# A change to a kernel

A Trainium2 kernel in Tile for eight cores. Each change is traced through the code before it is run; then its result is given, and at the end why.

## The inputs

From the reference program:

~~~python
kernel_name = 'mk_adaln_ffn_d1_seqx_r4_6d815f'
~~~

The reference program's inputs, by name, type and shape, before any split over the cores:

~~~text
x: bfloat16 [64, 64, 256]
cond_512: bfloat16 [64, 128]
L0_cond_down_project: bfloat16 [256, 64]
L0_cond_down_gamma: bfloat16 [128, 64]
L0_cond_down_beta: bfloat16 [128, 64]
L0_cond_up_project: bfloat16 [64, 256]
L0_cond_up_gamma: bfloat16 [128, 256]
L0_cond_up_beta: bfloat16 [128, 256]
L0_ffn_attn_norm_w: bfloat16 [256]
L0_ffn_ffn_norm_w: bfloat16 [256]
L0_ffn_qkv_w: bfloat16 [256, 1536]
L0_ffn_qkv_b: bfloat16 [1536]
L0_ffn_proj_w: bfloat16 [1024, 256]
L0_ffn_proj_b: bfloat16 [256]
L0_ffn_attn_sink: bfloat16 [16]
L0_ffn_gate_w: bfloat16 [256, 32]
L0_ffn_gate_b: bfloat16 [32]
L0_ffn_W_up: bfloat16 [32, 256, 512]
L0_ffn_W_down: bfloat16 [32, 256, 256]
~~~

## The kernel

This version passes the check below.

~~~python
import numpy as np
import concourse.bass as bass
from concourse import mybir
from concourse.libnrt import PhysicalAddress, get_dma_mask_from_physical, logical_to_physical_core_id
BF = mybir.dt.bfloat16
F16 = mybir.dt.float16
F32 = mybir.dt.float32
AF = mybir.ActivationFunctionType
ALU = mybir.AluOpType
AX = mybir.AxisListType
def input_shard_spec():
    ax = ("core_a", "core_b", "hbm")
    return {"x": (ax, None, None), "cond_512": (ax, None)}
def const_tables():
    pos = np.arange(64, dtype=np.float32) / 32.0
    inv = (1.0 / 150000.0 ** (np.arange(0, 64, 2, dtype=np.float32) / 64.0)).astype(np.float32)
    f = inv[:, None] * pos[None, :]
    cos = np.repeat(np.cos(f), 2, axis=0)
    sin = np.repeat(np.sin(f), 2, axis=0)
    cos = np.concatenate([cos, cos], 0)
    sin = np.concatenate([sin, sin], 0)
    rope = np.stack([cos, sin, cos / 8, sin / 8, sin / 8, -cos / 8], 1)
    ident = np.eye(128, dtype=np.float32)
    q = np.arange(128) % 64
    mask = np.where(np.arange(64)[None, :] > q[:, None], -1e30, 0.0).astype(np.float32)
    tri = (np.arange(128)[:, None] < np.arange(32)[None, :]).astype(np.float32)
    ev = np.arange(128, dtype=np.float32)[:, None]
    iota = np.broadcast_to(np.arange(128, dtype=np.float32)[None, :], (128, 128))
    return np.concatenate([ident, rope.reshape(128, 384), mask, tri, ev, iota], 1).astype(np.float32)
def bc(ap, axis, n):
    a = ap.unsqueeze(axis)
    shp = list(a.shape)
    shp[axis] = n
    return a.to_broadcast(shp)
def kernel(tc, ins, outs):
    nc = tc.nc
    E = 32
    x, cond = ins["x"], ins["cond_512"]
    L = {k[3:]: v for k, v in ins.items() if k.startswith("L0_")}
    import contextlib
    with contextlib.ExitStack() as st:
        wp = st.enter_context(tc.sbuf_pool(name="wp", bufs=1))
        bp = st.enter_context(tc.sbuf_pool(name="bp", bufs=1))
        sp = st.enter_context(tc.sbuf_pool(name="sp", bufs=2))
        pp = st.enter_context(tc.psum_pool(name="pp", bufs=3))
        cur = [0]
        nc.scalar.preload_act_table_set("natural_log_exp_and_others") if hasattr(nc.scalar, "preload_act_table_set") else nc.preload_act_table_set("natural_log_exp_and_others")
        def bank(dt=F32, shape=(128, 512), g=None):
            return pp.tile(list(shape), dt, name=f"bk{cur[0] if g is None else g}")
        def W(shape, dt, name):
            return wp.tile(list(shape), dt, name=name)
        pid = nc.partition_id()
        x_sb = bp.tile([128, 4, 256], BF, name="x_sb")
        cond_sb = W([8, 128], BF, "cond_sb")
        ctab = W([128, 737], F32, "ctab")
        dgb = W([128, 2, 64], BF, "dgb")
        ugb = W([128, 2, 256], BF, "ugb")
        pd = W([128, 2, 64], BF, "pd")
        pu = W([128, 256], BF, "pu")
        wq = W([128, 2, 512], BF, "wq")
        wqs = bp.tile([128, 4096], BF, name="yT")
        wqv = wqs[:, 0:2048].rearrange("p (k n) -> p k n", k=2)
        qbv = W([1, 256], BF, "qbv")
        wo = W([128, 8, 256], BF, "wo")
        wg = W([128, 2, 32], BF, "wg")
        gb = W([1, 32], BF, "gb")
        wup = W([128, E, 2, 512], BF, "wup")
        wdn = W([128, E, 2, 256], BF, "wdn")
        tabs = nc.inline_tensor(const_tables(), name="ctabs")
        qkvb = L["ffn_qkv_b"]
        vr = W([24, 64], BF, "vr")
        nr = W([6, 128], BF, "nr")
        srow = W([1, 16], BF, "srow")
        nc.sync.dma_start(out=x_sb[:], in_=x[:, :, :].flatten().rearrange("(i p d) -> p i d", p=128, d=256))
        nc.scalar.dma_start(out=cond_sb[:], in_=cond[:, :])
        nc.sync.dma_start(out=ctab[:, 0:128], in_=tabs[:, 0:128])
        nc.sync.dma_start(out=ctab[:, 128:737], in_=tabs[:, 128:737])
        nc.scalar.dma_start(out=dgb[:, 0, :], in_=L["cond_down_gamma"][:, :])
        nc.scalar.dma_start(out=dgb[:, 1, :], in_=L["cond_down_beta"][:, :])
        nc.scalar.dma_start(out=pd[:], in_=L["cond_down_project"][:, :].rearrange("(k p) h -> p k h", p=128))
        nc.sync.dma_start(out=ugb[:, 0, :], in_=L["cond_up_gamma"][:, :])
        nc.sync.dma_start(out=ugb[:, 1, :], in_=L["cond_up_beta"][:, :])
        nc.sync.dma_start(out=pu[0:64, :], in_=L["cond_up_project"][:, :])
        nc.sync.dma_start(out=pu[64:128, :], in_=L["cond_up_project"][:, :])
        nc.sync.dma_start(out=wqv, in_=L["ffn_qkv_w"][:, 0:1024].rearrange("(k p) n -> p k n", p=128))
        nc.sync.dma_start(out=wq[:], in_=L["ffn_qkv_w"][:, 1024:1536].rearrange("(k p) n -> p k n", p=128))
        nc.gpsimd.dma_start(out=nr[0:2, :], in_=L["ffn_attn_norm_w"][:].rearrange("(k p) -> k p", p=128))
        nc.gpsimd.dma_start(out=nr[2:4, :], in_=L["ffn_ffn_norm_w"][:].rearrange("(k p) -> k p", p=128))
        nc.gpsimd.dma_start(out=nr[4:6, :], in_=L["ffn_proj_b"][:].rearrange("(k p) -> k p", p=128))
        nc.gpsimd.dma_start(out=vr[:], in_=qkvb[:].rearrange("(r d) -> r d", d=64))
        nc.gpsimd.dma_start(out=srow[:], in_=L["ffn_attn_sink"][:].unsqueeze(0))
        nc.gpsimd.dma_start(out=qbv[:], in_=qkvb[1280:1536].unsqueeze(0))
        nc.gpsimd.dma_start(out=gb[:], in_=L["ffn_gate_b"][:].unsqueeze(0))
        wov = L["ffn_proj_w"][:, :].rearrange("(g h r d) n -> h d g r n", g=2, h=2, r=4)
        for hh in range(2):
            for g in range(2):
                nc.sync.dma_start(out=wo[hh * 64:hh * 64 + 64, g * 4:g * 4 + 4, :], in_=wov[hh][:, g])
        nc.sync.dma_start(out=wg[:], in_=L["ffn_gate_w"][:, :].rearrange("(k p) n -> p k n", p=128))
        for e in range(0, E, 4):
            nc.sync.dma_start(out=wup[:, e:e + 4].rearrange("p e k n -> p (e k) n"),
                              in_=L["ffn_W_up"][e:e + 4].rearrange("e (k p) n -> p (e k) n", p=128))
            nc.sync.dma_start(out=wdn[:, e:e + 4].rearrange("p e k n -> p (e k) n"),
                              in_=L["ffn_W_down"][e:e + 4].rearrange("e (k p) n -> p (e k) n", p=128))
        idb = W([128, 128], BF, "idb")
        idh = W([128, 128], F16, "idh")
        rope = W([128, 6, 64], F16, "rope")
        maskt = W([128, 64], BF, "maskt")
        ones = W([128, 128], BF, "ones")
        nc.vector.tensor_copy(idb[:], ctab[:, 0:128])
        nc.gpsimd.tensor_copy(idh[:], ctab[:, 0:128])
        nc.gpsimd.tensor_copy(rope[:].rearrange("p a b -> p (a b)"), ctab[:, 128:512])
        nc.gpsimd.tensor_copy(maskt[:], ctab[:, 512:576])
        nc.vector.memset(ones[:], 1.0)
        S0, S1, N1 = 20, 28, 112
        trib = W([32, 32], BF, "trib")
        nc.gpsimd.tensor_copy(trib[:], ctab[0:32, 576:608])
        iop = W([32, N1], F32, "iop")
        nc.gpsimd.tensor_scalar(iop[:], ctab[0:32, 609:609 + N1], 1.0, None, op0=ALU.add)
        evb = W([32, 1], BF, "evb")
        nc.gpsimd.tensor_copy(evb[:], ctab[0:32, 608:609])
        tvb = W([32, 4], BF, "tvb")
        for i in range(4):
            nc.gpsimd.memset(tvb[:, i:i + 1], float(i))
        onesf = W([128, 128], F32, "onesf")
        nc.vector.memset(onesf[:], 1.0)
        nhalf = W([128, 1], F32, "nhalf")
        nc.vector.memset(nhalf[:], -0.5)
        vrr = W([24, 64], BF, "vrr")
        v2_ = vr[:].rearrange("p (j t) -> p t j", t=2)
        r2_ = vrr[:].rearrange("p (j t) -> p t j", t=2)
        nc.gpsimd.tensor_scalar(r2_[:, 0], v2_[:, 1], -1.0, None, op0=ALU.mult)
        nc.gpsimd.tensor_copy(r2_[:, 1], v2_[:, 0])
        wkr = W([128, 2, 256], BF, "wkr")
        for k in range(2):
            src = wq[:, k, 0:256].rearrange("p (j t) -> p t j", t=2)
            dst = wkr[:, k, :].rearrange("p (j t) -> p t j", t=2)
            nc.gpsimd.tensor_scalar(dst[:, 0], src[:, 1], -1.0, None, op0=ALU.mult)
            nc.gpsimd.tensor_copy(dst[:, 1], src[:, 0])
        wqp = W([128, 2, 8, 128], BF, "wqp")
        for k in range(2):
            for g in range(2):
                nc.vector.tensor_copy(wqp[:, k, g * 4:g * 4 + 4, :].rearrange("p r (h d) -> p r h d", h=2),
                                      wqv[:, k, g * 512:g * 512 + 512].rearrange("p (h r d) -> p r h d", h=2, r=4))
        condT = W([128, 8], BF, "condT")
        t = bank(BF, (128, 1024))
        nc.tensor.transpose(t[:, 0:8], cond_sb[:], idb[0:8, 0:8])
        nc.vector.tensor_copy(condT[:], t[:, 0:8])
        xT = W([128, 2, 512], BF, "xT")
        t = bank(BF, (128, 1024))
        for k in range(2):
            for i in range(4):
                nc.tensor.transpose(t[:, k * 512 + i * 128:k * 512 + i * 128 + 128], x_sb[:, i, k * 128:k * 128 + 128], idb[:])
        nc.scalar.copy(xT[:].rearrange("p k t -> p (k t)"), t[:])
        cdx = sp.tile([128, 8, 64], BF, name=f"ab{cur[0]}", bufs=2)
        nc.vector.tensor_copy(cdx[:], bc(condT[:], 2, 64))
        wd = sp.tile([128, 2, 8, 64], BF, name=f"pT{cur[0]}", bufs=1)
        dbb = sp.tile([128, 8, 64], BF, name=f"kt{cur[0]}", bufs=2)
        for hb in range(2):
            t = bank()
            t4 = t[:].rearrange("p (b two h) -> p b two h", b=4, two=2)
            for b in range(4):
                bb = hb * 4 + b
                nc.tensor.matmul(t[:, b * 128:b * 128 + 128], condT[:, bb:bb + 1].to_broadcast([128, 128]),
                                 dgb[:].rearrange("p a h -> p (a h)"), start=True, stop=True)
            nc.vector.tensor_tensor(wd[:, :, hb * 4:hb * 4 + 4, :], bc(pd[:], 2, 4), bc(t4[:, :, 0, :], 1, 2), op=ALU.mult)
            nc.scalar.copy(dbb[:, hb * 4:hb * 4 + 4, :], t4[:, :, 1, :])
        act = W([128, 4, 64], BF, "act")
        t = bank()
        for i in range(4):
            for par in range(2):
                b = 2 * i + par
                o = t[par * 64:par * 64 + 64, i * 64:i * 64 + 64]
                for n, lhs in enumerate([wd[:, 0, b, :], wd[:, 1, b, :], dbb[:, b, :], dbb[:, b, :]]):
                    nc.tensor.matmul(o, lhs, xT[:, n % 2, b * 64:b * 64 + 64], start=(n == 0), stop=(n == 3))
        nc.scalar.activation(act[:].rearrange("p i t -> p (i t)"), t[:, 0:256], AF.Relu)
        h0 = bp.tile([128, 2, 512], F32, name="h0")
        wu = sp.tile([128, 4, 256], BF, name="p20", bufs=1)
        ubb = sp.tile([128, 4, 256], BF, name="p21", bufs=1)
        for i in range(4):
            t = bank()
            nc.tensor.matmul(t[:], cdx[:, 2 * i:2 * i + 2, :].rearrange("p a h -> p (a h)"),
                             ugb[:].rearrange("p a h -> p (a h)"), start=True, stop=True)
            nc.vector.tensor_tensor(wu[:, i, :], pu[:], t[:, 0:256], op=ALU.mult)
            nc.scalar.copy(ubb[:, i, :], t[:, 256:512])
        for par in range(2):
            t = bank()
            t4 = t[:].rearrange("p (d i q) -> p d i q", d=2, i=4)
            ph = slice(par * 64, par * 64 + 64)
            for d in range(2):
                nc.tensor.matmul(t4[:, d], idb[:], xT[:, d, :].rearrange("p (i a q) -> p a i q", a=2, q=64)[:, par],
                                 start=(d == 0), stop=False, skip_group_check=True)
            for d in range(2):
                for i in range(4):
                    for lhs in (wu, ubb):
                        nc.tensor.matmul(t4[:, d, i, :], lhs[ph, i, d * 128:d * 128 + 128],
                                         act[ph, i, :], start=False, stop=True, skip_group_check=True)
            for d in range(2):
                o = h0[:, d, :].rearrange("p (i a q) -> p a i q", a=2, q=64)[:, par]
                if par == 0:
                    nc.scalar.copy(o, t4[:, d])
                else:
                    nc.vector.tensor_copy(o, t4[:, d])
        vec = W([128, 26], F32, "vec")
        t = bank(BF, (128, 1024))
        for hh in range(2):
            nc.tensor.transpose(t[hh * 64:hh * 64 + 64, 0:24], vr[:], idb[0:24, 0:24])
            nc.tensor.transpose(t[hh * 64:hh * 64 + 64, 24:48], vrr[:], idb[0:24, 0:24])
        nc.tensor.transpose(t[:, 48:54], nr[:], idb[0:6, 0:6])
        t2 = bank()
        for hh in range(2):
            nc.tensor.matmul(t2[hh * 64:hh * 64 + 64, 0:16], ones[0:1, 0:64], srow[:], start=True, stop=True)
        for hh in range(2):
            hs = slice(hh * 64, hh * 64 + 64)
            nc.vector.tensor_copy(vec[hs, 0:8].rearrange("p (g r) -> p g r", g=2),
                                  t[hs, 0:16].rearrange("p (g h r) -> p h g r", g=2, h=2)[:, hh])
            nc.vector.tensor_copy(vec[hs, 8:10], t[hs, 16 + hh:20:2])
            nc.vector.tensor_copy(vec[hs, 10:12], t[hs, 40 + hh:44:2])
            nc.vector.tensor_copy(vec[hs, 18:26].rearrange("p (g r) -> p g r", g=2),
                                  t2[hs, 0:16].rearrange("p (g h r) -> p h g r", g=2, h=2)[:, hh])
        nc.vector.tensor_copy(vec[:, 12:18], t[:, 48:54])
        qbf = vec[:, 0:8]
        kbf = [vec[:, 8:10], vec[:, 10:12]]
        nwf = vec[:, 12:16].rearrange("p (a k) -> p a k", a=2)
        pbf = vec[:, 16:18]
        sinkf = vec[:, 18:26]
        epsc = W([128, 1], F32, "epsc")
        nc.gpsimd.memset(epsc[:], 1e-5)
        rst = {}
        def rms_a(src, g, fast=True):
            cur[0] = g
            ts = slice(g * 256, g * 256 + 256)
            sq = sp.tile([128, 2, 256], BF, name=f"sq{g}", bufs=1)
            nc.scalar.activation(sq[:], src[:, :, ts], AF.Square, scale=1.0 / 16)
            t = bank()
            if fast:
                for k in range(2):
                    nc.tensor.matmul(t[:, 0:256], ones[:], sq[:, k, :], start=(k == 0), stop=(k == 1))
                rb = sp.tile([128, 256], F32, name=f"dg{g}", bufs=1)
                nc.scalar.activation(rb[:], t[:, 0:256], AF.Ln, bias=epsc[:])
                nc.scalar.activation(rb[:], rb[:], AF.Exp, scale=-0.5)
                rst[g] = rb
                return
            for j in range(2):
                for k in range(2):
                    nc.tensor.matmul(t[:, 256 + j:257 + j], sq[:, k, j * 128:j * 128 + 128], ones[:, 0:1], start=(k == 0), stop=(k == 1))
            rs = sp.tile([128, 2], F32, name=f"rs{g}", bufs=1)
            nc.vector.tensor_scalar(rs[:], t[:, 256:258], 1e-5, None, op0=ALU.add)
            nc.gpsimd.tensor_tensor(rs[:], rs[:], nhalf[:].to_broadcast([128, 2]), op=ALU.pow)
            rst[g] = rs
        def rms_b(src, out, wsel, g, fast=True):
            cur[0] = g
            ts = slice(g * 256, g * 256 + 256)
            if fast:
                rb = rst[g]
            else:
                dg = sp.tile([128, 256], F32, name=f"dg{g}", bufs=1)
                for j in range(2):
                    nc.vector.tensor_scalar(dg[:, j * 128:j * 128 + 128], ctab[:, 0:128], rst[g][:, j:j + 1], None, op0=ALU.mult)
                rb = bank()
                for j in range(2):
                    nc.tensor.matmul(rb[:, j * 128:j * 128 + 128], onesf[:], dg[:, j * 128:j * 128 + 128], start=True, stop=True)
            for k in range(2):
                nc.vector.scalar_tensor_tensor(out[:, k, ts], src[:, k, ts], nwf[:, wsel, k:k + 1], rb[:, 0:256], op0=ALU.mult, op1=ALU.mult)
        hT = bp.tile([128, 2, 512], F16, name="hT")
        h2 = bp.tile([128, 2, 512], F16, name="h2")
        v_sb = W([128, 4, 256], F16, "v_sb")
        kr = W([128, 2, 2, 512], F16, "kr")
        qr = bp.tile([128, 8, 2, 512], F16, name="big")
        yT = bp.tile([128, 4096], F16, name="yT")[:].rearrange("p (c t) -> p c t", c=8)
        x2 = h0
        kst, qst = {}, {}
        def k_mm(g, gp):
            cur[0] = g
            ts = slice(g * 256, g * 256 + 256)
            ab = sp.tile([128, 2, 256], F16, name=f"ab{g}", bufs=2)
            t = bank()
            for w in range(2):
                for k in range(2):
                    lhs = wq[:, k, gp * 128:gp * 128 + 128] if w == 0 else wkr[:, k, gp * 128:gp * 128 + 128]
                    nc.tensor.matmul(t[:, w * 256:w * 256 + 256], lhs, hT[:, k, ts], start=(k == 0), stop=(k == 1))
            for w in range(2):
                nc.scalar.activation(ab[:, w, :], t[:, w * 256:w * 256 + 256], AF.Identity, bias=kbf[w][:, gp:gp + 1])
            kst[g, gp] = ab
        def k_rope(g, gp):
            ts = slice(g * 256, g * 256 + 256)
            ab = kst[g, gp]
            for s in range(2):
                tt = sp.tile([128, 2, 256], F16, name=f"kt{g}", bufs=2)
                nc.vector.tensor_tensor(tt[:].rearrange("p w (b t) -> p w b t", b=4), ab[:].rearrange("p w (b t) -> p w b t", b=4),
                                        bc(rope[:, 2 + 2 * s:4 + 2 * s, :], 2, 4), op=ALU.mult)
                nc.vector.tensor_tensor(kr[:, gp, s, ts], tt[:, 0, :], tt[:, 1, :], op=ALU.add)
        def q_mm(g, c0):
            cur[0] = g
            ts = slice(g * 256, g * 256 + 256)
            t = bank()
            qa = qst[g, c0] = sp.tile([128, 2, 256], F16, name=f"qa{g}", bufs=2 + 2 * g)
            for c in (c0, c0 + 1):
                for k in range(2):
                    nc.tensor.matmul(t[:, (c - c0) * 256:(c - c0) * 256 + 256], wqp[:, k, c, :], hT[:, k, ts], start=(k == 0), stop=(k == 1))
            for c in (c0, c0 + 1):
                nc.scalar.activation(qa[:, c - c0, :], t[:, (c - c0) * 256:(c - c0) * 256 + 256], AF.Identity, bias=qbf[:, c:c + 1])
        def q_rope(g, c0):
            ts = slice(g * 256, g * 256 + 256)
            qa = qst[g, c0]
            for c in (c0, c0 + 1):
                nc.vector.tensor_tensor(qr[:, c, :, ts].rearrange("p s (b t) -> p s b t", b=4),
                                        bc(qa[:, c - c0, :].rearrange("p (b t) -> p b t", b=4), 1, 2),
                                        bc(rope[:, 0:2, :], 2, 4), op=ALU.mult)
        def vpart(g):
            cur[0] = g
            t = bank()
            for i in (2 * g, 2 * g + 1):
                o = t[:, (i % 2) * 256:(i % 2) * 256 + 256]
                for k in range(2):
                    nc.tensor.matmul(o, hT[:, k, i * 128:i * 128 + 128], wq[:, k, 256:512], start=(k == 0), stop=False)
                nc.tensor.matmul(o, ones[0:1, :], qbv[:], start=False, stop=True)
            nc.scalar.copy(v_sb[:, 2 * g:2 * g + 2, :], t[:].rearrange("p (i n) -> p i n", i=2))
        p2s = {}
        sst = {}
        def qk(b):
            cur[0] = b // 4
            if b % 2 == 0:
                p2s[b // 2] = sp.tile([128, 8, 2, 64], F16, name=f"p2{cur[0]}", bufs=1)
            S = bank(F32, (128, 8, 64))
            nc.tensor.matmul(S[:].rearrange("p c k -> p (c k)"), idb[:], bc(maskt[:], 1, 8), start=True, stop=False, skip_group_check=True)
            for c in range(8):
                for s in range(2):
                    for hh in range(2):
                        hs = slice(hh * 64, hh * 64 + 64)
                        nc.tensor.matmul(S[hs, c, :], qr[hs, c, s, b * 64:b * 64 + 64], kr[hs, c // 4, s, b * 64:b * 64 + 64],
                                         start=False, stop=True, skip_group_check=True)
            sst[b] = dict(S=S)
        def smax(*bs):
            for b in bs:
                cur[0] = b // 4
                mx = sst[b]["mx"] = sp.tile([128, 8], F32, name=f"mx{cur[0]}", bufs=3)
                nc.vector.tensor_reduce(mx[:], sst[b]["S"][:], axis=AX.X, op=ALU.max)
            for b in bs:
                mx = sst[b]["mx"]
                nc.vector.tensor_tensor(mx[:], mx[:], sinkf, op=ALU.max)
        def sexp(*bs):
            for b in bs:
                cur[0] = b // 4
                mx = sst[b]["mx"]
                dd = sp.tile([128, 512], F32, name=f"dd{cur[0]}", bufs=2)
                nc.vector.tensor_tensor(dd[:].rearrange("p (c k) -> p c k", c=8), sst[b]["S"][:], bc(mx[:], 2, 64), op=ALU.subtract)
                es = sst[b]["es"] = sp.tile([128, 8], F32, name=f"es{cur[0]}", bufs=2)
                nc.gpsimd.tensor_tensor(es[:], sinkf, mx[:], op=ALU.subtract)
                pe = sst[b]["pe"] = sp.tile([128, 8, 64], F16, name=f"pe{cur[0]}", bufs=2)
                nc.scalar.activation(pe[:].rearrange("p c k -> p (c k)"), dd[:], AF.Exp)
                nc.scalar.activation(es[:], es[:], AF.Exp)
        def snorm(*bs, split=False):
            sms = []
            for b in bs:
                cur[0] = b // 4
                sm = sp.tile([128, 8], F32, name=f"sm{cur[0]}", bufs=2)
                nc.vector.tensor_reduce(sm[:], sst[b]["pe"][:], axis=AX.X, op=ALU.add)
                sms.append(sm)
            for b, sm in zip(bs, sms):
                nc.vector.tensor_tensor(sm[:], sm[:], sst[b]["es"][:], op=ALU.add)
            for b, sm in zip(bs, sms):
                nc.vector.reciprocal(sm[:], sm[:])
            for b, sm in zip(bs, sms):
                eng = nc.vector if split and b % 2 else nc.gpsimd
                eng.tensor_tensor(p2s[b // 2][:, :, b % 2, :], sst[b]["pe"][:], bc(sm[:], 2, 64), op=ALU.mult)
        pTs = {}
        def turnp(i):
            cur[0] = i // 2
            p2 = p2s[i]
            pT = pTs[i] = sp.tile([128, 8, 128], F16, name=f"pT{cur[0]}", bufs=1)
            t = bank(F16, (128, 1024))
            for c in range(8):
                nc.tensor.transpose(t[:, c * 128:c * 128 + 128], p2[:, c].rearrange("p a k -> p (a k)"), idh[:])
            for gp in range(2):
                nc.scalar.copy(pT[:, gp * 4:gp * 4 + 4].rearrange("p c t -> p (c t)"), t[:, gp * 512:gp * 512 + 512])
        def attend(i):
            cur[0] = i // 2
            pT = pTs[i]
            for par in range(2):
                yp = bank()
                y4 = yp[:].rearrange("p (g r q) -> p g r q", g=2, r=4)
                ps = slice(par * 64, par * 64 + 64)
                for gp in range(2):
                    for hh in range(2):
                        nc.tensor.matmul(y4[hh * 64:hh * 64 + 64, gp], v_sb[ps, i, (2 * gp + hh) * 64:(2 * gp + hh) * 64 + 64],
                                         pT[ps, gp * 4:gp * 4 + 4, hh * 64:hh * 64 + 64], start=True, stop=True, skip_group_check=True)
                b = 2 * i + par
                nc.scalar.copy(yT[:, :, b * 64:b * 64 + 64], yp[:].rearrange("p (c q) -> p c q", c=8))
        ya = pp.tile([128, 4, 256], F32, name="ya", bufs=1)
        msk = W([128, 4, 32], BF, "msk")
        cw = W([128, 4, 32], BF, "cw")
        cT = W([32, 512], BF, "cT")
        acb = W([32, 4], BF, "acb")
        slot = W([32, 6], F32, "slot")
        sel0 = W([32, 2, S0], BF, "sel0")
        sel1 = W([32, 4, N1], BF, "sel1")
        csel = W([128, S0 + N1], F32, "csel")
        lst = W([1, 2 * (S0 + N1) + 8], mybir.dt.int32, "lst")
        L1 = 2 * S0
        pst = {}
        def proj_mm(i):
            g = i // 2
            cur[0] = g
            if i % 2 == 0:
                pst[g] = bank()
            t = pst[g]
            for d in range(2):
                o = t[:, d * 256 + (i % 2) * 128:d * 256 + (i % 2) * 128 + 128]
                for c in range(8):
                    nc.tensor.matmul(o, wo[:, c, d * 128:d * 128 + 128], yT[:, c, i * 128:i * 128 + 128], start=(c == 0), stop=(c == 7))
        def proj_x2(g):
            ts = slice(g * 256, g * 256 + 256)
            t = pst[g]
            for d in range(2):
                nc.vector.scalar_tensor_tensor(x2[:, d, ts], t[:, d * 256:d * 256 + 256], pbf[:, d:d + 1], h0[:, d, ts], op0=ALU.add, op1=ALU.add)
        def residual(g):
            for i in (2 * g, 2 * g + 1):
                for d in range(2):
                    o = ya[:, i, d * 128:d * 128 + 128]
                    nc.tensor.matmul(o, x2[:, d, i * 128:i * 128 + 128], ctab[:, 0:128], start=(i % 2 == 0 and d == 0), stop=True, skip_group_check=True)
                    nc.tensor.matmul(o, xT[:, d, i * 128:i * 128 + 128], idb[:], start=False, stop=True, skip_group_check=True)
        gst = {}
        def gate_a(g):
            cur[0] = g
            lg = bank()
            for i in (2 * g, 2 * g + 1):
                o = lg[:, (i % 2) * 32:(i % 2) * 32 + 32]
                for k in range(2):
                    nc.tensor.matmul(o, h2[:, k, i * 128:i * 128 + 128], wg[:, k, :], start=(k == 0), stop=False)
                nc.tensor.matmul(o, ones[0:1, :], gb[:], start=False, stop=True)
            lgs = sp.tile([128, 2, 32], F32, name=f"lgs{g}", bufs=1)
            m8 = sp.tile([128, 2, 8], F32, name=f"m8{g}", bufs=1)
            nc.vector.tensor_copy(lgs[:], lg[:, 0:64].rearrange("p (i e) -> p i e", i=2))
            gi = slice(2 * g, 2 * g + 2)
            for j in range(2):
                nc.vector.max(m8[:, j, :], lgs[:, j, :])
            nc.vector.tensor_tensor(msk[:, gi, :], lgs[:], bc(m8[:, :, 3], 2, 32), op=ALU.is_ge)
            t = bank()
            for j in range(2):
                nc.tensor.matmul(t[0:32, j:j + 1], msk[:, 2 * g + j, :], ones[:, 0:1], start=True, stop=True)
            nc.vector.tensor_scalar(acb[:, gi], t[0:32, 0:2], 0.5, None, op0=ALU.is_ge)
            gd = sp.tile([128, 2, 32], F32, name=f"gd{g}", bufs=1)
            nc.vector.tensor_tensor(gd[:], lgs[:], bc(m8[:, :, 0], 2, 32), op=ALU.subtract)
            nc.scalar.activation(gd[:], gd[:], AF.Exp)
            gst[g] = gd
        def gate_b(g):
            cur[0] = g
            gi = slice(2 * g, 2 * g + 2)
            rk = bank()
            a0, a1 = acb[:, 2 * g:2 * g + 1], acb[:, 2 * g + 1:2 * g + 2]
            nc.tensor.matmul(rk[0:32, 0:2], trib[:], acb[:, gi], start=True, stop=False, skip_group_check=True)
            nc.tensor.matmul(rk[0:32, 1:2], ones[0:32, 0:32], a0, start=False, stop=True, skip_group_check=True)
            if g == 0:
                nc.tensor.matmul(rk[0:32, 2:3], ones[0:32, 0:32], a0, start=False, stop=True, skip_group_check=True)
                nc.tensor.matmul(rk[0:32, 2:3], ones[0:32, 0:32], a1, start=False, stop=True, skip_group_check=True)
                nc.vector.scalar_tensor_tensor(slot[:, 4:6], rk[0:32, 0:2], 1.0, acb[:, gi], op0=ALU.add, op1=ALU.mult)
                nc.vector.tensor_tensor(sel0[:], bc(iop[:, 0:S0], 1, 2), bc(slot[:, 4:6], 2, S0), op=ALU.is_equal)
                lists(sel0, [0, 1], 0, 0, S0)
                nc.vector.tensor_scalar(ov[:], rk[0:32, 2:3], -float(S0), 0.0, op0=ALU.add, op1=ALU.max)
                nc.gpsimd.tensor_scalar(slot[:, 0:2], slot[:, 4:6], -float(S0), None, op0=ALU.add)
                nc.gpsimd.tensor_scalar(ov[:], ov[:], 1.0, None, op0=ALU.add)
            else:
                nc.vector.scalar_tensor_tensor(slot[:, 2:4], rk[0:32, 0:2], ov[:], acb[:, gi], op0=ALU.add, op1=ALU.mult)
                nc.vector.tensor_tensor(sel1[:, :, 0:S1], bc(iop[:, 0:S1], 1, 4), bc(slot[:, 0:4], 2, S1), op=ALU.is_equal)
                lists(sel1, range(4), L1, 0, S1)
        def gate_c(g):
            cur[0] = g
            gi = slice(2 * g, 2 * g + 2)
            gd = gst[g]
            nc.vector.tensor_tensor(gd[:], gd[:], msk[:, gi, :], op=ALU.mult)
            gs = sp.tile([128, 2], F32, name=f"gs{g}", bufs=1)
            nc.vector.tensor_reduce(gs[:], gd[:], axis=AX.X, op=ALU.add)
            nc.vector.reciprocal(gs[:], gs[:])
            nc.vector.tensor_tensor(cw[:, gi, :], gd[:], bc(gs[:], 2, 32), op=ALU.mult)
            t = bank(BF, (128, 1024))
            for j in range(2):
                nc.tensor.transpose(t[0:32, j * 128:j * 128 + 128], cw[:, 2 * g + j, :], idb[:])
            nc.vector.tensor_copy(cT[:, g * 256:g * 256 + 256], t[0:32, 0:256])
            if g == 0:
                weights(sel0, [0, 1], 0, 0, S0)
            else:
                weights(sel1, range(4), S0, 0, S1)
        ov = W([32, 1], F32, "ov")
        def lists(sel, tiles, base, lo, hi):
            n = hi - lo
            t = bank()
            for q in range(2):
                for j, i in enumerate(tiles):
                    nc.tensor.matmul(t[0:1, q * n:q * n + n], evb[:] if q == 0 else tvb[:, i:i + 1], sel[:, i, lo:hi],
                                     start=(j == 0), stop=(j == len(tiles) - 1))
            nc.vector.tensor_copy(lst[:, base + 2 * lo:base + 2 * hi].rearrange("p (s q) -> p q s", q=2),
                                  t[0:1, 0:2 * n].rearrange("p (q s) -> p q s", q=2))
        def weights(sel, tiles, base, lo, hi):
            t = bank()
            for j, i in enumerate(tiles):
                nc.tensor.matmul(t[:, 0:hi - lo], cT[:, i * 128:i * 128 + 128], sel[:, i, lo:hi], start=(j == 0), stop=(j == len(tiles) - 1))
            nc.vector.tensor_scalar(csel[:, base + lo:base + hi], t[:, 0:hi - lo], 0.5 if base == 0 else 1.0, None, op0=ALU.mult)
        wupf = wup[:].rearrange("p e k n -> p e (k n)")
        wdnf = wdn[:].rearrange("p e k n -> p e (k n)")
        PE = mybir.EngineType.PE
        def mg():
            st_["r"] += 1
            return 0 if st_["s"] < S0 + 2 else st_["r"] % 2
        def up(ve, vt, ccol, use_tanh):
            ug = bank(g=mg())
            for k in range(2):
                nc.tensor.matmul(ug[:], h2[:, k, bass.ds(vt * 128, 128)], wupf[:, bass.ds(ve, 1), k * 512:k * 512 + 512].rearrange("p a n -> p (a n)"),
                                 start=(k == 0), stop=(k == 1))
            if use_tanh:
                tu = sp.tile([128, 512], F32, name="dd0", bufs=2)
                nc.scalar.activation(tu[:, 0:256], ug[:, 256:512], AF.Tanh, scale=0.5)
                nc.scalar.activation(tu[:, 256:512], ug[:, 0:256], AF.Copy, scale=ccol)
                return ug, tu
            sg = sp.tile([128, 256], BF, name="sg", bufs=2)
            nc.scalar.activation(sg[:], ug[:, 256:512], AF.Silu)
            return ug, sg
        def mix(ug, sg, ccol, use_tanh):
            hm = sp.tile([128, 256], BF, name="hm", bufs=3)
            if use_tanh:
                nc.vector.scalar_tensor_tensor(sg[:, 0:256], sg[:, 0:256], 1.0, ug[:, 256:512], op0=ALU.add, op1=ALU.mult)
                nc.gpsimd.tensor_tensor(hm[:], sg[:, 0:256], sg[:, 256:512], op=ALU.mult)
            else:
                nc.vector.scalar_tensor_tensor(hm[:], ug[:, 0:256], ccol, sg[:], op0=ALU.mult, op1=ALU.mult)
            return hm
        def turn(hm):
            tp = bank(BF, (128, 1024), g=mg())
            for f in range(2):
                nc.tensor.transpose(tp[:, f * 128:f * 128 + 128], hm[:, f * 128:f * 128 + 128], idb[:])
            hT_ = sp.tile([128, 256], BF, name="hmT", bufs=3)
            nc.scalar.copy(hT_[:], tp[:, 0:256])
            return hT_
        def down(ve, vt, hT_):
            for f in range(2):
                nc.tensor.matmul(ya[:, bass.ds(vt, 1), :].rearrange("p a n -> p (a n)"), hT_[:, f * 128:f * 128 + 128],
                                 wdnf[:, bass.ds(ve, 1), f * 256:f * 256 + 256].rearrange("p a n -> p (a n)"),
                                 start=False, stop=True, skip_group_check=True)
        def load(a, n):
            v = nc.values_load_multi_w_load_instructions(lst[0:1, a:a + 2 * n] if isinstance(a, int) else lst[0:1, bass.ds(a, 2 * n)], engines=(PE,), min_val=0, max_val=E - 1,
                                                         skip_runtime_bounds_check_because="an index by construction")[1]
            return [(v[2 * j], nc.s_assert_within(v[2 * j + 1], 0, 3, skip_runtime_bounds_check_because="an index by construction")) for j in range(n)]
        st_ = dict(vals=[], ug={}, hm={}, ht={}, s=0, r=0)
        NT = S0 + S1
        def moe(n):
            for _ in range(n):
                s = st_["s"]
                vals, ug, hm, ht = st_["vals"], st_["ug"], st_["hm"], st_["ht"]
                if s < S0 and s % 5 == 0:
                    vals += load(2 * s, 5)
                elif S0 <= s < NT and (s - S0) % 7 == 0:
                    vals += load(L1 + 2 * (s - S0), 7)
                if 2 <= s < NT + 2:
                    ht[s - 2] = turn(hm.pop(s - 2))
                if s < NT:
                    ug[s] = up(*vals[s], csel[:, s:s + 1], s < S0)
                if 1 <= s < NT + 1:
                    hm[s - 1] = mix(*ug.pop(s - 1), csel[:, s - 1:s], s - 1 < S0)
                if 3 <= s < NT + 3:
                    down(*vals[s - 3], ht.pop(s - 3))
                st_["s"] += 1
        def warm(n):
            for _ in range(n):
                nc.tensor.matmul(ya[:, 0:2, :].rearrange("p i n -> p (i n)"), idb[:], bc(idb[:], 1, 4), start=True, stop=True, skip_group_check=True)
        order = st.enter_context(contextlib.ExitStack())
        order.enter_context(tc.manual_schedule())
        rms_a(h0, 0)
        warm(6)
        rms_b(h0, hT, 0, 0)
        k_mm(0, 0)
        q_mm(0, 0)
        k_mm(0, 1)
        q_mm(0, 2)
        k_rope(0, 0)
        q_rope(0, 0)
        rms_a(h0, 1)
        k_rope(0, 1)
        q_rope(0, 2)
        q_mm(0, 4)
        q_mm(0, 6)
        rms_b(h0, hT, 0, 1)
        q_rope(0, 4)
        q_rope(0, 6)
        vpart(0)
        warm(2)
        qk(0)
        qk(1)
        k_mm(1, 0)
        k_mm(1, 1)
        smax(0, 1)
        sexp(0, 1)
        qk(2)
        q_mm(1, 0)
        qk(3)
        smax(2, 3)
        snorm(0, 1)
        q_mm(1, 2)
        sexp(2, 3)
        q_mm(1, 4)
        q_mm(1, 6)
        vpart(1)
        warm(5)
        turnp(0)
        snorm(2, 3, split=True)
        warm(2)
        attend(0)
        warm(2)
        k_rope(1, 0)
        proj_mm(0)
        warm(2)
        turnp(1)
        k_rope(1, 1)
        warm(4)
        attend(1)
        q_rope(1, 0)
        q_rope(1, 2)
        q_rope(1, 4)
        warm(3)
        proj_mm(1)
        proj_x2(0)
        warm(5)
        rms_a(x2, 0)
        q_rope(1, 6)
        qk(4)
        smax(4)
        rms_b(x2, h2, 1, 0)
        qk(5)
        gate_a(0)
        residual(0)
        smax(5)
        gate_b(0)
        gate_c(0)
        sexp(4, 5)
        qk(6)
        moe(1)
        smax(6)
        moe(1)
        snorm(4, 5, split=True)
        moe(1)
        sexp(6)
        qk(7)
        moe(1)
        smax(7)
        moe(1)
        turnp(2)
        sexp(7)
        moe(1)
        snorm(6, 7, split=True)
        attend(2)
        moe(1)
        proj_mm(2)
        moe(1)
        turnp(3)
        moe(1)
        attend(3)
        moe(2)
        proj_mm(3)
        proj_x2(1)
        moe(1)
        rms_a(x2, 1, False)
        moe(2)
        rms_b(x2, h2, 1, 1, False)
        moe(1)
        gate_a(1)
        moe(1)
        gate_b(1)
        moe(1)
        gate_c(1)
        residual(1)
        moe(2)
        t = bank()
        for i in range(4):
            nc.tensor.matmul(t[0:1, 0:1], acb[:, i:i + 1], ones[0:32, 0:1], start=(i == 0), stop=(i == 3))
        nc.vector.tensor_copy(lst[:, L1 + 2 * N1:L1 + 2 * N1 + 1], t[0:1, 0:1])
        moe(1)
        nact = nc.values_load(lst[0:1, L1 + 2 * N1:L1 + 2 * N1 + 1], min_val=0, max_val=128, skip_runtime_bounds_check_because="a count of 128 flags")
        moe(NT + 3 - st_["s"])
        order.close()
        with tc.If(nact > S0 + S1):
            nc.vector.tensor_tensor(sel1[:, :, S1:N1], bc(iop[:, S1:N1], 1, 4), bc(slot[:, 0:4], 2, N1 - S1), op=ALU.is_equal)
            lists(sel1, range(4), L1, S1, N1)
            weights(sel1, range(4), S0, S1, N1)
            with tc.For_i(S1, nact - S0, 1) as s:
                ve, vt = load(s * 2 + L1, 1)[0]
                cc = csel[:, bass.ds(s + S0, 1)]
                down(ve, vt, turn(mix(*up(ve, vt, cc, False), cc, False)))
        ob = bp.tile([128, 4, 256], BF, name="x_sb")
        for i in range(2):
            nc.vector.tensor_copy(ob[:, 2 * i, :], ya[:, 2 * i, :])
            nc.scalar.copy(ob[:, 2 * i + 1, :], ya[:, 2 * i + 1, :])
        every = bp.tile([128, 2, 7, 512], BF, name="big")
        with tc.collective(replica_groups=[list(range(8))], shared_outs=[every[:]], sems=2) as cc:
            for arm in tc.SwitchCoreId([mybir.EngineType.Pool], n=128):
                r = arm.logical % 8
                root = arm.logical - r
                def phys(q):
                    return logical_to_physical_core_id(root + q, arm.node_id_4)
                def mask(q):
                    return get_dma_mask_from_physical(phys(q), phys(0))
                if r:
                    pa = PhysicalAddress.from_phys(phys(0), node_id=arm.node_id_4)
                    for c in range(2):
                        cc.remote_dma(every[:, c, r - 1, :], ob[:, 2 * c:2 * c + 2, :].rearrange("p i d -> p (i d)"), remote_sem=cc.sems[c],
                                      pid=pa.pnc, routing_id=pa.rid, dma_engine_mask=mask(r))
                else:
                    cc.wait_entry_barrier(synchronizes=[every[:]])
                    for c in range(2):
                        cc.wait_inc(cc.sems[c], sum(bin(mask(q)).count("1") for q in range(1, 8)), acquire=[every[:, c]])
        ov_ = outs[0][:, :, :].flatten().rearrange("(r i p d) -> p r i d", r=8, i=4, p=128)
        with tc.If(pid == 0):
            for c in range(2):
                nc.scalar.dma_start(out=ov_[:, 0, 2 * c:2 * c + 2], in_=ob[:, 2 * c:2 * c + 2, :])
                for i in range(2):
                    (nc.scalar if i else nc.sync).dma_start(out=ov_[:, 1:8, 2 * c + i], in_=every[:, c, :, i * 256:i * 256 + 256])
~~~

## The check

Each version is built for the chip and then run in the instruction-level simulator with its race detector on. The run must end, and the outputs must be finite and agree with the reference within bounds. A version can fail by a data race, a semaphore race, a deadlock, NaN or inf, wrong values, a read of memory that it has not written, or a refusal by the build. The simulator fills memory that was never written with NaN and refuses most reads of bytes that still belong to an earlier tile. Tile gives a tile its slot at its first write; tiles of one tag take their slots in the order in which the code first writes them, while other ready work may be reordered; a deadlock over slots is found when the kernel is built.

## Change 1, to the kernel above

~~~diff
--- before.py
+++ after.py
@@ -372,7 +372,8 @@
             for c in range(8):
                 nc.tensor.transpose(t[:, c * 128:c * 128 + 128], p2[:, c].rearrange("p a k -> p (a k)"), idh[:])
             for gp in range(2):
-                nc.scalar.copy(pT[:, gp * 4:gp * 4 + 4].rearrange("p c t -> p (c t)"), t[:, gp * 512:gp * 512 + 512])
+                cp = nc.vector.tensor_copy if gp and i < 2 else nc.scalar.copy
+                cp(pT[:, gp * 4:gp * 4 + 4].rearrange("p c t -> p (c t)"), t[:, gp * 512:gp * 512 + 512])
         def attend(i):
             cur[0] = i // 2
             pT = pTs[i]
@@ -385,7 +386,8 @@
                         nc.tensor.matmul(y4[hh * 64:hh * 64 + 64, gp], v_sb[ps, i, (2 * gp + hh) * 64:(2 * gp + hh) * 64 + 64],
                                          pT[ps, gp * 4:gp * 4 + 4, hh * 64:hh * 64 + 64], start=True, stop=True, skip_group_check=True)
                 b = 2 * i + par
-                nc.scalar.copy(yT[:, :, b * 64:b * 64 + 64], yp[:].rearrange("p (c q) -> p c q", c=8))
+                cp = nc.vector.tensor_copy if par and i < 2 else nc.scalar.copy
+                cp(yT[:, :, b * 64:b * 64 + 64], yp[:].rearrange("p (c q) -> p c q", c=8))
         ya = pp.tile([128, 4, 256], F32, name="ya", bufs=1)
         msk = W([128, 4, 32], BF, "msk")
         cw = W([128, 4, 32], BF, "cw")
@@ -591,44 +593,47 @@
         q_mm(1, 0)
         qk(3)
         smax(2, 3)
+        q_mm(1, 2)
+        q_mm(1, 4)
         snorm(0, 1)
-        q_mm(1, 2)
-        sexp(2, 3)
-        q_mm(1, 4)
         q_mm(1, 6)
         vpart(1)
+        sexp(2, 3)
         warm(5)
         turnp(0)
+        k_rope(1, 0)
         snorm(2, 3, split=True)
+        warm(4)
+        attend(0)
+        turnp(1)
         warm(2)
-        attend(0)
-        warm(2)
-        k_rope(1, 0)
+        k_rope(1, 1)
         proj_mm(0)
-        warm(2)
-        turnp(1)
-        k_rope(1, 1)
-        warm(4)
         attend(1)
         q_rope(1, 0)
+        warm(2)
+        proj_mm(1)
+        proj_x2(0)
+        warm(4)
+        rms_a(x2, 0)
+        nc.scalar.preload_act_table_set("exp_and_others") if hasattr(nc.scalar, "preload_act_table_set") else nc.preload_act_table_set("exp_and_others")
         q_rope(1, 2)
         q_rope(1, 4)
-        warm(3)
-        proj_mm(1)
-        proj_x2(0)
-        warm(5)
-        rms_a(x2, 0)
+        warm(4)
+        rms_b(x2, h2, 1, 0)
+        gate_a(0)
+        warm(2)
+        gate_b(0)
+        moe(1)
+        gate_c(0)
         q_rope(1, 6)
         qk(4)
         smax(4)
-        rms_b(x2, h2, 1, 0)
         qk(5)
-        gate_a(0)
+        smax(5)
+        moe(1)
+        sexp(4, 5)
         residual(0)
-        smax(5)
-        gate_b(0)
-        gate_c(0)
-        sexp(4, 5)
         qk(6)
         moe(1)
         smax(6)
~~~

### Trace

1. The diff, in order.
 - `turnp`: for `gp == 1` and `i < 2`, the copy from F16 PSUM bank `t` to `pT` moves from ScalarE to VectorE.
 - `attend`: for `par == 1` and `i < 2`, the copy from F32 bank `yp` to `yT` moves to VectorE.
 - Schedule, first part: `q_mm(1, 2)` and `q_mm(1, 4)` go before `snorm(0, 1)`, and `sexp(2, 3)` goes after `vpart(1)`. Tags touched, among others: `qa1`, `bk0`, `bk1`, `dd0`, `pe0`.
 - Schedule, middle: `k_rope(1, 0)`, `attend(0)`, `turnp(1)`, `k_rope(1, 1)` and `proj_mm(0)` are reordered. Tags: `pT0`, `kt1`, `bk0`. The `warm` counts change, in `ya` bank 0.
 - A second `preload_act_table_set("exp_and_others")` follows `rms_a(x2, 0)`.
 - `rms_b(x2, h2, 1, 0)`, `gate_a(0)`, `warm(2)`, `gate_b(0)` move ahead of `qk(4)`. A `moe(1)` is put between `gate_b(0)` and `gate_c(0)`, and another between `smax(5)` and `sexp(4, 5)`. `residual(0)` comes after `sexp(4, 5)`.

2. Are the new VectorE copies legal? `t` is F16 in PSUM and is only read; `pT` is F16 in SBUF. `yp` is F32 in PSUM and `yT` F16 in SBUF. The Trainium skill's PSUM page allows VectorE to read PSUM at any dtype and restricts only narrow writes into PSUM; the destinations here are SBUF. In `turnp` ScalarE and VectorE read the same bank, columns 0:512 and 512:1024. The same page says that two engines reading one bank and quadrant at once collide. The two copies name one tile, and Tile's bank-level tracking serializes a same-bank pair of two engines within a tensor. In `attend` each `par` has its own `yp`, read by one engine. Both closed.

3. Can the single `pT0` slot block? `turnp(0)` writes it, `attend(0)` reads it, and only then does `turnp(1)` write the next tile, read by `attend(1)`. The order in the new list is `turnp(0)`, `attend(0)`, `turnp(1)`, `attend(1)`, so the reader of the old tile is always ahead.

4. Do PSUM tags run short? `bk0` and `bk1` have three banks each, and `ya` takes 4 × 256 × 4 = 4096 bytes, two banks: eight in all. S for blocks 2 and 3 holds two `bk0` banks until `sexp(2, 3)`. Between `qk(3)` and that call the list has `q_mm(1, …)` and `vpart(1)`, all on `bk1`, plus `snorm`, which takes no bank. Later `pst[0]` holds one `bk0` bank from `proj_mm(0)` to `proj_x2(0)`, with `attend(1)` taking two `yp` tiles, which the copies free. S for blocks 4 and 5 is on `bk1` up to `sexp(4, 5)`; the second `moe(1)` uses `mg()`, which returns 0 while `st_["s"] < 22`, so it stays on `bk0`. No shortage.

5. Do SBUF tags run short? `qa1` has `2 + 2 * g` = 4 buffers and four `q_mm(1, …)` calls before their `q_rope`s. `ab1` has two, for `k_mm(1, 0)` and `k_mm(1, 1)`. `mx1` has three: blocks 4 and 5 are read at `sexp(4, 5)`, before `smax(6)` and `smax(7)`. All fit.

6. Does the later `residual(0)` wipe an expert sum? It writes `ya` tiles 0 and 1 with `start` true at `i % 2 == 0 and d == 0`, which clears the bits of bank 0. `down` starts at `3 <= s`. The trips are s = 0 (after `gate_b`), s = 1 (after `smax(5)`), then `residual(0)`, then s = 2 after `qk(6)`, and s = 3 after `smax(6)`. The first `down` follows `residual(0)`. The last `warm` is the `warm(2)` before `gate_b(0)`, also earlier, so its `start=True` destroys nothing that is kept.

7. Does the new table set lose a function? `rms_a(x2, 0)`, the last `AF.Ln`, is before it; `rms_a(x2, 1, False)` takes the `ALU.pow` route. The Trainium skill lists exp and tanh in `exp_and_others`, and says that the compiler's back end loads a set ahead of an activation that needs one. Closed.

8. What does the `moe(1)` between `gate_b(0)` and `gate_c(0)` read? With s = 0: `vals += load(2 * s, 5)` reads `lst[0:1, 0:10]`. `gate_b(0)` calls `lists(sel0, [0, 1], 0, 0, S0)`, which writes `lst[:, 0:40]`. Written first. `h2` for tokens 0 to 255 was written by `rms_b(x2, h2, 1, 0)`, and list 0 names tiles 0 and 1 only. Written first.

9. And its weight column? The call is `up(*vals[s], csel[:, s:s + 1], s < S0)`: s = 0 gives `csel[:, 0:1]` with `use_tanh` true. Inside, `nc.scalar.activation(tu[:, 256:512], ug[:, 0:256], AF.Copy, scale=ccol)` reads all 128 partitions of that column as the scale, so `up` itself reads it, not only the later `mix`. Who writes `csel`? Only `nc.vector.tensor_scalar(csel[:, base + lo:base + hi], …)` in `weights`. With base 0 that is called from `gate_c(0)` as `weights(sel0, [0, 1], 0, 0, S0)`, the call after this `moe(1)`.

10. Could anything else cover those bytes? `csel = W([128, S0 + N1], F32, "csel")` is a tile with no memset and no DMA. The other `weights` calls use base `S0` and come later. Dependencies follow traced order, so the later write waits for this read, not the reverse; and `manual_schedule` keeps the written order on each engine. Before the change `gate_c(0)` preceded every `moe`. The tile has not even had its first write, when it gets its slot. The s = 1 trip is after `gate_c(0)` and reads column 1, which is written.

11. Weighing. The engine moves, the slots and the `ya` order close. The read of `csel[:, 0:1]` before its only writer is certain on every schedule and comes before any output. NaN in expert slot 0 would be only its consequence. The forecast is a refusal or stop at a read of memory that was never written.

Verdict before the run: it reads memory that it has not written, or goes out of bounds (chance of passing: 3 in 100).

### Result

The version read memory that it had not written, or went out of bounds.

~~~text
concourse.bass_interp.WorkerFailure: Worker process crashed during simulation: 1 (exit code 1), 2 (exit code 1), 3 (exit code 1), 4 (exit code 1), 5 (exit code 1), 6 (exit code 1), 7 (exit code 1), 8 (exit code 1)
Worker 1 raised RuntimeError: Attempt to read data for sbuf tensor csel_375 (id: 62) accessed memory that's uninitialized
(The other workers' errors are in this exception's `raised`, and on stderr.)
~~~

## Trying a fix

Step 9 found it: `csel_375` in the message is the tile `csel`, whose column 0 trip s = 0 reads as `scale` before `gate_c(0)` calls `weights`. The repair must put that writer ahead of the trip; the `moe(1)` then still stands well ahead of `qk(4)`.

~~~diff
--- before.py
+++ after.py
@@ -625,6 +625,6 @@
         warm(2)
         gate_b(0)
-        moe(1)
         gate_c(0)
+        moe(1)
         q_rope(1, 6)
         qk(4)
~~~

`gate_c(0)` writes `csel[:, 0:20]` before trips 0 to 19 read it. Trip 20 is now reached after `gate_c(1)` and `residual(1)`, so its list, weight column and `ya` bank are ready too. In `gate_c(0)` the `bk0` banks are short-lived, and `ug[0]` is taken after them. `residual(0)` still precedes trip 3, the first `down`. A fault elsewhere in the reordering, hidden by the early stop, is the remaining risk. Chance of passing: 88 in 100.

The patched version passed the check.

The run confirms that `csel` column 0 is written before trip s = 0 once `gate_c(0)` comes first; the patched version was not run on a chip. The patch cures the fault. It gives up issuing trip 0's load and matmuls ahead of `gate_c(0)`. The try's "well ahead of `qk(4)`" is false: only `q_rope(1, 6)` stands between. Behind `q_rope(1, 6)` the trip would also follow its writer.

## Why change 1 failed

The deciding rule is the check's: no read of memory that was never written. Tile's dependencies follow the traced accesses, so they cannot move a later write ahead of an earlier read.

A chip would be harmed: stale SBUF bytes would scale slot 0's product, which `down` adds into `ya`.

The trace in hindsight. Steps 9 and 10 decided it. Step 9's aside "not only the later `mix`" is false for this trip: with `use_tanh` true, `mix` is handed `ccol` and does not use it, so `up` is the only reader. Step 10's "`manual_schedule` keeps the written order" adds nothing for this pair, since the read is on ScalarE and the write on VectorE; the traced dependency suffices without it. The failing version's simulation stopped early and settled nothing on the values of steps 2, 6 and 7. The patched version keeps the edits that those steps and steps 3 to 5 weigh, and it built and passed, which supports their conclusions in the simulator without testing any hunk alone.

To carry over. When a pipeline trip is moved ahead of the stage that fills its per-slot scalars, list every operand of each instruction in that trip, scale columns included, and find its writer earlier in the traced order; hoist only the part whose operands are already written.
